# A change to a kernel

A Trainium2 kernel in Tile. Each change is traced through the code before it is run; then its result is given, and at the end why.

## The inputs

From the reference program:

~~~python
kernel_name = 'mk_adaln_ffn_d1_seqx_r2_4aee00'
~~~

The reference program's inputs, by name, type and shape:

~~~text
x: float32 [4, 1024, 1024]
fside_BxSxS_0: float32 [4, 1024, 1024]
cond_512: float32 [4, 256]
L0_cond_w: float32 [1024]
L0_cond_u: float32 [1024]
L0_ffn_w_r: float32 [1024]
L0_ffn_b_r: float32 []
L0_ffn_w1: float32 [1024, 4096]
L0_ffn_b1: float32 [4096]
L0_ffn_w2: float32 [4096, 1024]
L0_ffn_b2: float32 [1024]
~~~

## The kernel

This version passes the check below. Parts that the changes do not touch are left out, as marked.

~~~python
from contextlib import ExitStack
from itertools import chain
import numpy as np
import concourse.bass as bass
import concourse.tile as tile
from concourse import bass_isa, mybir
from concourse.masks import make_identity
from concourse._compat import with_exitstack
F32 = mybir.dt.float32
F16 = mybir.dt.float16
BF16 = mybir.dt.bfloat16
I32 = mybir.dt.int32
AF = mybir.ActivationFunctionType
ALU = mybir.AluOpType
AX = mybir.AxisListType
PSUM = bass.MemoryType.PSUM
DRAM = bass.MemoryType.DRAM
B, T, C, F, TD = 4, 1024, 1024, 4096, 256
K = T // 2
P = 128
NT = T // P
NC = C // P
NF = F // P
NS = K // P
G = 2
FG = NF // G
FAST, FAST1 = 2, 3
SEVEN = (1, 2, 6, 7, 5, 4, 3)
NP = FG // 2
E30 = float(np.exp(np.float32(30.0)))
@with_exitstack
def adaln_ffn(ctx, tc, x, f, cond, cw, cu, w_r, b_r, w1, b1, w2, b2, out):
    nc = tc.nc
    V, A, PE, PL, SP = nc.vector, nc.scalar, nc.tensor, nc.gpsimd, nc.sync
    const = ctx.enter_context(tc.tile_pool(name="const", bufs=1))
    sm = ctx.enter_context(tc.tile_pool(name="sm", bufs=2))
    dram = ctx.enter_context(tc.tile_pool(name="dram", bufs=1, space=DRAM))
    wpool = ctx.enter_context(tc.tile_pool(name="wpool", bufs=4))
    early = ExitStack()
    rawp = early.enter_context(tc.tile_pool(name="rawp", bufs=3, side="right"))
    first = ExitStack()
    pp1 = first.enter_context(tc.tile_pool(name="pp1", bufs=1))
    pp2 = first.enter_context(tc.tile_pool(name="pp2", bufs=2))
    pq = first.enter_context(tc.tile_pool(name="pq", bufs=1, space=PSUM))
    x_rows = x.rearrange("b t c -> (b t) c")
    out_rows = out.rearrange("b t c -> (b t) c")
    yscr = [dram.tile([T, C], F32, name=f"yscr{b}") for b in range(B)]
    w1s = [dram.tile([P, 4096], F16, name=f"w1s{i}") for i in range(16)]
    w2s = [dram.tile([P, 4096], F16, name=f"w2s{i}") for i in range(16)]
    w1t = [dram.tile([P, 4096], F16, name=f"w1t{i}") for i in range(16)]
    w2t = [dram.tile([P, 4096], F16, name=f"w2t{i}") for i in range(16)]
    ident = const.tile([P, P], F32, name="ident")
    make_identity(nc, ident)
    ones = const.tile([P, P], F32, name="ones")
    PL.memset(ones, 1.0)
    iota = const.tile([P, K], F16, name="iota")
    PL.iota(iota, pattern=[[1, K]], base=0, channel_multiplier=0, allow_small_or_imprecise_dtypes=True)
    tok = const.tile([P, NT], F16, name="tok")
    PL.iota(tok, pattern=[[P, NT]], base=0, channel_multiplier=1, allow_small_or_imprecise_dtypes=True)
    after = const.tile([P, T], mybir.dt.int8, name="after")
# ... lines 61 to 64 left out
    behind = const.tile([P, NT], F32, name="behind")
    PL.iota(behind, pattern=[[-P, NT]], base=T - 1, channel_multiplier=-1, allow_small_or_imprecise_dtypes=True)
    one = const.tile([P, 1], F16, name="one")
    PL.memset(one, 1.0)
    ngd = const.tile([P, 2], F32, name="ngd")
    PL.memset(ngd[:, 0:1], -1e-8)
    PL.memset(ngd[:, 1:2], 1e-8)
    junk_a = const.tile([P, T], BF16, name="junk_a")
    junk_v = const.tile([P, K], BF16, name="junk_v")
    cols = const.tile([P, NF + 2 * NC], F32, name="cols")
# ... lines 75 to 77 left out
    small = pp1.tile([NF + 2 * NC, P], F32, name="small")
    cnd = pp1.tile([P, B * TD // P], F32, name="cnd")
    own = const.tile([P, B], F32, name="own")
    wr_b = const.tile([P, C], F32, name="wr_b")
    b2_b = const.tile([P, C], F32, name="b2_b")
    br_b = const.tile([P, 1], F32, name="br_b")
    def small_inputs():
        A.dma_start(out=small[0:NF, :], in_=b1.rearrange("(a p) -> a p", p=P))
        A.dma_start(out=small[NF : NF + NC, :], in_=cw.rearrange("(a p) -> a p", p=P))
        A.dma_start(out=small[NF + NC : NF + 2 * NC, :], in_=cu.rearrange("(a p) -> a p", p=P))
        A.dma_start(out=cnd, in_=cond.rearrange("b (q t) -> (b q) t", t=B * TD // P))
        PL.affine_select(own, ones[:, 0:B], pattern=[[-P // B, B]], compare_op=ALU.is_ge, fill=0.0, base=0, channel_multiplier=1)
        PL.affine_select(own, own, pattern=[[P // B, B]], compare_op=ALU.is_gt, fill=0.0, base=P // B, channel_multiplier=-1)
    def wide_inputs():
        SP.dma_start(out=wr_b, in_=w_r.rearrange("(o c) -> o c", o=1).to_broadcast([P, C]))
        SP.dma_start(out=br_b, in_=b_r.rearrange("(o c) -> o c", o=1).to_broadcast([P, 1]))
    def step(gen):
        return next(gen, "end") if gen is not None else "end"
    def pow2_scale(dst, src, name, room=0):
        t = sm.tile([P, 1], I32, name=f"pw_t{name}", tag="pw_t")
        e = sm.tile([P, 2], I32, name=f"pw_e{name}", tag="pw_e")
        V.tensor_scalar(t, src.bitcast(I32), 23, None, ALU.logical_shift_right)
        V.tensor_scalar(t, t, 1, None, ALU.add)
        V.tensor_scalar(t, t, 1, None, ALU.logical_shift_right)
        V.tensor_scalar(e[:, 0:1], t, -1, 205 - room, ALU.mult, ALU.add)
        V.tensor_scalar(e[:, 1:2], t, 49 + room, None, ALU.add)
        V.tensor_scalar(dst.bitcast(I32), e, 23, None, ALU.logical_shift_left)
    def sum_all(dst, src):
        r = sm.tile([P, 1], F32, name="sa_r")
        V.tensor_reduce(r, src, AX.X, ALU.add)
        ps = pm.tile([P, 1], F32, name="sa_ps", tag="pm")
        PE.matmul(ps, ones, r, start=True, stop=True)
        V.tensor_copy(dst, ps)
    dec = const.tile([P, B, NC], F32, name="dec")
    gain = const.tile([P, B, NC], F32, name="gain")
    start = const.tile([P, B, NC], F32, name="start")
    ngc = const.tile([P, B], F32, name="ngc")
    b1n = const.tile([P, 1], F32, name="b1n")
    sums = []
    def first_sums():
        r = sm.tile([P, 2], F32, name="sa_r2", bufs=1)
        for i, (_, src) in enumerate(sums):
            V.tensor_reduce(r[:, i : i + 1], src, AX.X, ALU.add)
        yield
        ps = pq.tile([P, 2], F32, name="sa_ps2", tag="kps0")
        PE.matmul(ps, ones, r, start=True, stop=True)
        for i, (dst, _) in enumerate(sums):
            V.tensor_copy(dst, ps[:, i : i + 1])
    def decays():
        psm = pq.tile([P, NF + 2 * NC], F32, name="psm", tag="num")
        PE.transpose(psm, small, ident[0 : NF + 2 * NC, 0 : NF + 2 * NC])
        V.tensor_copy(cols, psm)
        part = const.tile([P, 1], F32, name="part")
        V.tensor_reduce(part, cnd, AX.X, ALU.add)
        V.tensor_scalar(own, own, part, None, ALU.mult)
        dw = const.tile([P, NC], F32, name="dw")
        A.activation(dw, wc, AF.Exp)
        A.activation(dw, dw, AF.Exp, scale=-1.0)
        yield
        csum = pq.tile([P, B], F32, name="csum", tag="den", bufs=2)
        PE.matmul(csum, ones, own, start=True, stop=True)
        tf = const.tile([P, B], F32, name="tf")
        A.activation(tf, csum, AF.Tanh, scale=0.5)
        dsc = const.tile([P, B], F32, name="dsc")
        V.tensor_scalar(dsc, tf, 0.25, 0.75, ALU.mult, ALU.add)
        for b in range(B):
            V.tensor_scalar(dec[:, b, :], dw, dsc[:, b : b + 1], None, ALU.mult)
            if b == 0:
                yield
        V.tensor_scalar(tf, tf, 0.5, 0.5, ALU.mult, ALU.add)
        V.tensor_scalar(ngc, tf, -0.1, -0.4, ALU.mult, ALU.add)
        b1s = sm.tile([P, 1], F32, name="b1s", bufs=1)
        A.activation(junk_a[:, 0:NF], b1c, AF.Square, accum_out=b1s)
        yield
        sums.append((b1n, b1s))
    def gains():
        d, c = dec.rearrange("p b n -> p (b n)"), gain.rearrange("p b n -> p (b n)")
        dn = sm.tile([P, B * NC], F32, name="dn", bufs=1)
        V.tensor_scalar(dn, d, 1.0, -1.0, ALU.subtract, ALU.mult)
        V.scalar_tensor_tensor(c, d, 1.0, dn, ALU.add, ALU.mult)
        V.tensor_scalar(c, c, 2.0**-40, None, ALU.max)
        V.reciprocal(dn, c)
        V.tensor_tensor(start.rearrange("p b n -> p (b n)"), d, dn, ALU.mult)
    w1r = w1.rearrange("(kc p) (i c) -> i p kc c", p=P, c=2 * P)
    w2r = w2.rearrange("(i a p) (h c) -> h i p a c", p=P, a=4, h=2)
    frob = [[const.tile([P, 1], F32, name=f"frob{k}{g}") for g in range(G)] for k in range(2)]
    wsc = [[const.tile([P, 2], F32, name=f"wsc{k}{g}") for g in range(G)] for k in range(2)]
    NCH = 16 // G
    def wload(k, i, name, q=SP, pool=None):
        raw = (pool or rawp).tile([P, 2048], F32, name=f"{name}{k}_{i}", tag="big" if pool else "raw")
        if k == 0:
            q.dma_start(out=raw.rearrange("p (a c) -> p a c", a=8), in_=w1r[i])
        else:
            q.dma_start(out=raw.rearrange("p (a c) -> p a c", a=4), in_=w2r[i % 2, i // 2])
        return raw
    def weight_stats(k, g):
        st = const.tile([P, NCH], F32, name=f"st{k}{g}")
        raws = [wload(k, g * NCH, "raws")]
        for i in range(NCH):
            yield
            if i + 1 < NCH:
                raws.append(wload(k, g * NCH + i + 1, "raws"))
            A.activation(raws[i], raws[i], AF.Square, accum_out=st[:, i : i + 1])
        yield
        if k + g == 0:
            sums.append((frob[k][g], st))
        else:
            sum_all(frob[k][g], st)
        yield
        pow2_scale(wsc[k][g], frob[k][g], f"w{k}{g}", room=1)
    def pin(ins):
        tc.keep_in_program_order(ins)
    state = [dict() for _ in range(B)]
    def cond_tile(b, ct):
        st = state[b]
        if ct == 0:
            st["scp"] = sm.tile([P, NT, NC // 2], F32, name="scp")
            st["sqp"] = sm.tile([P, NC], F32, name="sqp")
        even = ct % 2 == 0
        cs2 = slice(ct // 2 * 2 * P, (ct // 2 + 1) * 2 * P)
        cs = slice(ct * P, (ct + 1) * P)
        db_ = dec[:, b, ct : ct + 1].to_broadcast([P, T])
        v = {}
        def pair(t):
            return t.rearrange("p n a c -> p n (a c)")
        def load():
            v["fk"] = cp2.tile([P, NT, P], F32, name="fk", tag="fk")
            SP.dma_start(out=v["fk"], in_=f[b].rearrange("(n p) c -> p n c", p=P)[:, :, cs])
            if even:
                st["xs"] = cp2.tile([P, NT, 2, P], F32, name="xs")
                SP.dma_start(out=pair(st["xs"]), in_=x[b].rearrange("(n p) c -> p n c", p=P)[:, :, cs2])
            v["xs"] = st["xs"]
            v["y"] = v["xs"][:, :, ct % 2, :]
        def s0():
            v["kps"] = kps = pc.tile([P, T], F32, name="kps", tag="pc")
            for n in range(NT):
                PE.transpose(kps[:, n * P : (n + 1) * P], v["fk"][:, n, :], ident)
        def exps():
            v["ek"] = cp1.tile([P, T], F32, name="ek")
            v["eu"] = cp1.tile([P, T], F32, name="eu")
            pin(A.activation(v["ek"], v["kps"], AF.Exp))
            pin(A.activation(v["eu"], v["kps"], AF.Exp, bias=uc[:, ct : ct + 1]))
        def s1():
            V.tensor_scalar(v["ek"], v["ek"], E30, gain[:, b, ct : ct + 1], ALU.min, ALU.mult)
            v["ekv"] = cp1.tile([P, T], F32, name="ekv")
            V.tensor_tensor(v["ekv"], v["ek"], v["kps"], ALU.mult)
            v["euv"] = cp1.tile([P, T], F32, name="euv")
            V.scalar_tensor_tensor(v["euv"], v["eu"], E30, v["kps"], ALU.min, ALU.mult)
            if even:
                SP.dma_start(out=out[b].rearrange("(n p) c -> p n c", p=P)[:, :, cs2], in_=pair(v["xs"]))
        def fore(to, src):
            v[to] = z = cp1.tile([P, T], F32, name=to)
            V.tensor_tensor_scan(z, db_, v[src], 0.0, ALU.mult, ALU.add)
            v["z" + to] = z0 = sm.tile([P, 1], F32, name="z0", bufs=4)
            V.tensor_scalar(z0, z[:, T - 1 : T], start[:, b, ct : ct + 1], None, ALU.mult)
        def back(to):
            z = v[to]
            V.tensor_tensor_scan(z[:, ::-1], db_, z[:, ::-1], v["z" + to], ALU.mult, ALU.add)
        def s2():
            fore("df", "ek")
            fore("nf", "ekv")
        def s3():
            back("nf")
        def s4():
            back("df")
            df = v["df"]
            V.scalar_tensor_tensor(df, v["eu"], E30, df, ALU.min, ALU.add)
        def relu():
            v["r0"] = r0 = cp1.tile([P, T], F32, name="r0")
            pin(A.activation(r0, v["df"], AF.Relu, bias=ngd[:, 0:1]))
        def ln():
            pin(A.activation(v["r0"], v["r0"], AF.Ln, bias=ngd[:, 1:2]))
        def recip():
            r0 = v["r0"]
            pin(A.activation(r0, r0, AF.Exp, scale=-1.0))
        def s4b():
            V.tensor_tensor(v["nf"], v["nf"], v["euv"], ALU.add)
        def s5():
            df, nf, r0 = v["df"], v["nf"], v["r0"]
            V.scalar_tensor_tensor(df, df, 1e-8, r0, ALU.max, ALU.mult)
            V.scalar_tensor_tensor(nf, nf, ngc[:, b : b + 1], r0, ALU.mult, ALU.mult)
            V.scalar_tensor_tensor(nf, df, 2.0, nf, ALU.subtract, ALU.mult)
        def s6():
            v["qps"] = qps = pc.tile([P, NT, P], F32, name="qps", tag="pc")
            for n in range(NT):
                PE.transpose(qps[:, n, :], v["nf"][:, n * P : (n + 1) * P], ident)
            A.activation(v["y"], v["y"], AF.Tanh, scale=0.5)
        def s7():
            y = v["y"]
            V.scalar_tensor_tensor(y, y, 1.0, v["qps"], ALU.add, ALU.mult)
            if not even:
                y2 = pair(v["xs"])
                for n in range(NT):
                    V.scalar_tensor_tensor(
                        junk_v[:, n % 2 * 2 * P : (n % 2 + 1) * 2 * P], y2[:, n, :], 1.0, wr_b[:, cs2], ALU.mult, ALU.mult,
                        accum_out=st["scp"][:, n, ct // 2 : ct // 2 + 1],
                    )
            A.activation(junk_a[:, 0:T].rearrange("p (n c) -> p n c", c=P), y, AF.Square, accum_out=st["sqp"][:, ct : ct + 1])
        def s8():
            if not even:
                SP.dma_start(out=yscr[b].rearrange("(n p) c -> p n c", p=P)[:, :, cs2], in_=pair(v["xs"]))
        v.update(load=load, s0=s0, exps=exps, s1=s1, s2=s2, s3=s3, s4=s4, relu=relu, ln=ln, recip=recip, s4b=s4b, s5=s5, s6=s6, s7=s7, s8=s8)
        return v
    def cond_steps(b):
        tiles = [cond_tile(b, ct) for ct in range(NC)]
# ... lines 283 to 298 left out
        for i in range(NC + 1):
            t = tiles[i] if i < NC else None
            p = tiles[i - 1] if i else None
            if t:
                if i + 1 < NC:
                    tiles[i + 1]["load"]()
                t["s1"]()
                yield
            if p:
                p["s5"]()
            yield
            if p:
                p["s6"]()
            if t:
                t["s2"]()
                yield
                t["s4"]()
                yield
                t["s3"]()
            if p:
                p["s7"]()
            yield
            if p:
                p["s8"]()
            if t:
                t["s4b"]()
                exps(t, tiles[i + 1] if i + 1 < NC else None)
                yield
    def first_tile(ct):
        b = 0
        st = state[0]
        cs = slice(ct * P, (ct + 1) * P)
        d = dec[:, 0, ct : ct + 1]
        db_ = d.to_broadcast([P, T])
        v = {}
        def scores(count):
            for _ in range(min(count, len(st["todo"]))):
                y, w, acc = st["todo"].pop(0)
                at = len(st["todo"]) % 2 * 2 * P
                V.scalar_tensor_tensor(junk_v[:, at : at + y.shape[-1]], y, 1.0, w, ALU.mult, ALU.mult, accum_out=acc)
        def load():
            v["fk"] = pp2.tile([P, NT, P], F32, name="fk0")
            (A if ct == 1 else SP).dma_start(out=v["fk"], in_=f[b].rearrange("(n p) c -> p n c", p=P)[:, :, cs])
        def loadx():
            v["xs"] = pp2.tile([P, NT, P], F32, name="xs0", bufs=3)
            (A if ct < 2 else SP).dma_start(out=v["xs"], in_=x[b].rearrange("(n p) c -> p n c", p=P)[:, :, cs])
        def s0():
            v["kps"] = kps = pq.tile([P, T], F32, name="kps0")
            for n in range(NT):
                PE.transpose(kps[:, n * P : (n + 1) * P], v["fk"][:, n, :], ident)
            v["ek"] = pp2.tile([P, T], F32, name="ek0")
            A.activation(v["ek"], kps, AF.Exp)
            if ct == 0:
                V.tensor_scalar(v["ek"], v["ek"], E30, None, ALU.min)
        def s0b():
            v["eu"] = pp2.tile([P, T], F32, name="eu0")
            A.activation(v["eu"], v["kps"], AF.Exp, bias=uc[:, ct : ct + 1])
            if ct % 2 == 0:
                st["y"] = pp2.tile([P, NT, 2, P], F32, name="y0", bufs=3)
            v["pair"] = st["y"].rearrange("p n a c -> p n (a c)")
            v["y"] = st["y"][:, :, ct % 2, :]
            A.activation(v["y"], v["xs"], AF.Tanh, scale=0.5)
            if ct > 1:
                PL.tensor_scalar(v["ek"], v["ek"], E30, None, ALU.min)
                PL.tensor_scalar(v["eu"], v["eu"], E30, None, ALU.min)
        def scan2(fw, bw, src):
            v[fw] = pp2.tile([P, T], F32, name=fw + "0")
            V.tensor_tensor_scan(v[fw], db_, v[src], 0.0, ALU.mult, ALU.add)
            v[bw] = pp2.tile([P, T + 1], F32, name=bw + "0")
            V.memset(v[bw][:, T : T + 1], 0.0)
            V.tensor_tensor_scan(v[bw][:, 0:T][:, ::-1], db_, v[src][:, ::-1], 0.0, ALU.mult, ALU.add)
        def sums(name, fw, bw, last):
            v[name] = ps = pq.tile([P, NT, P], F32, name=name, bufs=2 if name == "den" else 1)
            for n in range(NT):
                sl = slice(n * P, (n + 1) * P)
                PE.matmul(ps[:, n, :], v[fw][:, sl], ident, start=True, stop=False)
                PE.matmul(ps[:, n, :], v[bw][:, n * P + 1 : (n + 1) * P + 1], v["dg"], start=False, stop=False)
                PE.matmul(ps[:, n, :], v[last][:, sl], ident, start=False, stop=True)
        def s1():
            v["ekv"] = pp1.tile([P, T], F32, name="ekv0")
            if ct == 1:
                V.tensor_scalar(v["ek"], v["ek"], E30, None, ALU.min)
            V.tensor_tensor(v["ekv"], v["ek"], v["kps"], ALU.mult)
            if ct < 2:
                V.tensor_scalar(v["eu"], v["eu"], E30, None, ALU.min)
            v["euv"] = pp2.tile([P, T], F32, name="euv0")
            V.tensor_tensor(v["euv"], v["eu"], v["kps"], ALU.mult)
            SP.dma_start(out=out[b].rearrange("(n p) c -> p n c", p=P)[:, :, cs], in_=v["xs"])
        def s2():
            v["dg"] = dg = pp2.tile([P, P], F32, name="dg0")
            V.tensor_scalar(dg, ident, d, None, ALU.mult)
            scan2("df", "bb", "ek")
            scan2("nf", "nb", "ekv")
            sums("den", "df", "bb", "eu")
        def s2b():
            sums("num", "nf", "nb", "euv")
        def s3():
            v["r0"] = r0 = pp1.tile([P, NT, P], F32, name="r00")
            A.preload_act_table_set("natural_log_exp_and_others")
            A.activation(r0, v["den"], AF.Relu, bias=ngd[:, 0:1])
            A.activation(r0, r0, AF.Ln, bias=ngd[:, 1:2])
            A.activation(r0, r0, AF.Exp, scale=-1.0)
        def s4():
            r0 = v["r0"]
            v["e"] = e = pp1.tile([P, NT, P], F32, name="e0")
            V.scalar_tensor_tensor(e, v["den"], 1e-8, r0, ALU.max, ALU.mult)
            scores(2)
        def s4b():
            r0, y, e = v["r0"], v["y"], v["e"]
            V.scalar_tensor_tensor(r0, v["num"], ngc[:, b : b + 1], r0, ALU.mult, ALU.mult)
            scores(1)
            V.scalar_tensor_tensor(e, e, 2.0, r0, ALU.subtract, ALU.mult)
            scores(1)
            V.scalar_tensor_tensor(y, y, 1.0, e, ALU.add, ALU.mult)
            SP.dma_start(out=yscr[b].rearrange("(n p) c -> p n c", p=P)[:, :, cs], in_=y)
        def s5():
            y, ws = v["y"], cs
            col = ct // 2 if ct < NC - 2 else ct - NC // 2 + 1
            if ct % 2 and ct < NC - 2:
                y, ws = v["pair"], slice((ct - 1) * P, (ct + 1) * P)
            if ct % 2 or ct >= NC - 2:
                for n in range(NT):
                    st["todo"].append((y[:, n, :], wr_b[:, ws], st["scp"][:, n, col : col + 1]))
            A.activation(junk_a[:, 0:T].rearrange("p (n c) -> p n c", c=P), v["y"], AF.Square, accum_out=st["sqp"][:, ct : ct + 1])
        v.update(load=load, loadx=loadx, s0=s0, s0b=s0b, s1=s1, s2=s2, s2b=s2b, s3=s3, s4=s4, s4b=s4b, s5=s5, scores=scores)
        return v
    def first_cond(extra, later):
        st = state[0]
        st["scp"] = sm.tile([P, NT, NC // 2 + 1], F32, name="scp0", bufs=1)
        st["sqp"] = sm.tile([P, NC], F32, name="sqp")
        st["todo"] = []
        tiles = [first_tile(ct) for ct in range(NC)]
        A.preload_act_table_set("exp_and_others")
        tiles[0]["load"]()
        small_inputs()
        tiles[0]["loadx"]()
        tiles[1]["load"]()
        tiles[1]["loadx"]()
        step(later)
        tiles[0]["s0"]()
        step(later)
        tiles[0]["s0b"]()
        wide_inputs()
        for i in range(NC):
            if i + 2 < NC:
                tiles[i + 2]["load"]()
                tiles[i + 2]["loadx"]()
            tiles[i]["s1"]()
            if i:
                tiles[i - 1]["s3"]()
            else:
                step(extra)
            if i + 1 < NC:
                tiles[i + 1]["s0"]()
                tiles[i + 1]["s0b"]()
            if i:
                tiles[i - 1]["s2b"]()
            if i < NC - 1:
                step(extra)
            tiles[i]["s2"]()
            if i == 0:
                step(later)
            if i > 1:
                tiles[i - 2]["s5"]()
            if i:
                tiles[i - 1]["s4"]()
                tiles[i - 1]["s4b"]()
        step(extra)
        tiles[-1]["s3"]()
        tiles[-1]["s2b"]()
        tiles[-2]["s5"]()
        tiles[-2]["scores"](8)
        step(extra)
        step(later)
        both = first_sums()
        step(both)
        tiles[-1]["s4"]()
        step(both)
        tiles[-1]["s4b"]()
        tiles[-1]["s5"]()
        tiles[-1]["scores"](12)
        SP.dma_start(out=b2_b, in_=b2.rearrange("(o c) -> o c", o=1).to_broadcast([P, C]))
    def topk_steps(b):
        st = state[b]
        sc = sm.tile([P, NT], F32, name="sc")
        V.tensor_reduce(sc, st["scp"], AX.X, ALU.add)
        V.tensor_scalar(sc, sc, br_b, None, ALU.add)
        m = sm.tile([P, 1], F32, name="m")
        V.tensor_reduce(m, st["sqp"], AX.X, ALU.add)
        st["ma"] = ma = sm.tile([P, 1], F32, name="ma")
        PL.partition_all_reduce(ma, m, P, bass_isa.ReduceOp.max)
        sps = pc.tile([P, T], F32, name="sps", tag="pc")
        for n in range(NT):
            PE.transpose(sps[:, n * P : (n + 1) * P], sc[:, n : n + 1].to_broadcast([P, P]), ident)
        st["ysc"] = ysc = sm.tile([P, 2], F32, name="ysc")
        pow2_scale(ysc, ma, f"y{b}", room=2 if b >= FAST1 else 0)
        if b >= FAST1:
            bts = xp.tile([P, 4, T], F16, name="bts", tag="big")
            ysels = xp.tile([P, 2, C], F32, name="ysels", tag="big")
        yield
        rk = pm.tile([P, NT], F32, name="rk", tag="pm")
        won = sm.tile([P, NT], F32, name="won")
        for n in range(NT):
            lo = n * P
            bt = cp2.tile([P, T], F16, name="bt", bufs=3) if b < FAST1 else bts[:, n % 4, :]
            V.scalar_tensor_tensor(
                bt[:, lo:T], sps[:, lo:T], sc[:, n : n + 1], after[:, 0 : T - lo], ALU.is_le, ALU.mult,
                accum_out=won[:, n : n + 1],
            )
            for i in range(n, NT):
# ... lines 509 to 512 left out
            if n % 4 == 3:
                yield
        V.tensor_tensor(won, behind, won, ALU.subtract)
        rank = sm.tile([P, NT], F32, name="rank")
        V.tensor_tensor(rank, rk, won, ALU.add)
        ips = pm.tile([P, NS], F32, name="ips", tag="pm")
        for n in range(NT):
            if n % 2 == 0:
                hots = cp2.tile([P, T], F16, name="hots", tag="bt", bufs=3) if b < FAST1 else bts[:, n // 2, :]
# ... lines 522 to 528 left out
        st["idx"] = idx = sm.tile([P, NS], I32, name="idx")
        V.tensor_copy(idx, ips)
        st["idg"] = idg = sm.tile([P, NS], I32, name="idg", bufs=3)
        V.tensor_scalar(idg, ips, float(b * T), None, ALU.add)
        ysel = [None] * NS
        def gather(s):
            if b == 0:
                ysel[s] = ffn.tile([P, C], F32, name=f"ysel{s}", tag=f"xb{s}")
            else:
                ysel[s] = cp2.tile([P, C], F32, name=f"ysel{s}", tag="fk") if b < FAST1 else ysels[:, s % 2, :]
            PL.indirect_dma_start(
                out=ysel[s], out_offset=None, in_=yscr[b],
                in_offset=bass.IndirectOffsetOnAxis(ap=idx[:, s : s + 1], axis=0),
                bounds_check=T - 1, oob_is_err=False,
            )
        ahead = NS if b == 0 else 2
        for s in range(ahead):
            gather(s)
        yield
        yield
        st["xT"] = xT = ffn.tile([P, NC, 2, K], F16, name="xT")
        if b >= FAST1:
            x32 = [xp.tile([P, 4, K], F32, name=f"x32{h}", tag="big") for h in range(2)]
            st["xS"] = xS = xp.tile([P, NC, 2, K], F16, name="xS", bufs=1)
        for s in range(NS):
            for h in range(2):
                ps = pm.tile([P, 4, P], F32, name="xps", tag="pm")
# ... lines 556 to 559 left out
                lo = xT[:, h * 4 : h * 4 + 4, 1, s * P : (s + 1) * P]
                A.activation(hi, ps, AF.Copy, scale=st["ysc"][:, 0:1])
                V.scalar_tensor_tensor(lo, ps, st["ysc"][:, 0:1], hi, ALU.mult, ALU.subtract)
                if b >= FAST1:
                    A.activation(x32[h][:, :, s * P : (s + 1) * P], ps, AF.Copy)
            if s + ahead < NS:
                gather(s + ahead)
            yield
        if b >= FAST1:
            for h in range(2):
                a11, a21, a12, a22 = x32[h].rearrange("p (m a) (t c) -> a t p m c", a=2, t=2).rearrange("a t p m c -> (a t) p m c")
                left_sums(a22, a11, a21, a12, a11, a12, a21, a22)
                for q in range(2):
                    src = x32[h][:, 2 * q : 2 * q + 2, :]
                    hi, lo = [xS[:, 4 * h + 2 * q : 4 * h + 2 * q + 2, i, :] for i in range(2)]
                    A.activation(hi, src, AF.Copy, scale=st["ysc"][:, 0:1])
                    V.scalar_tensor_tensor(lo, src, st["ysc"][:, 0:1], hi, ALU.mult, ALU.subtract)
                    yield
    def base_load(b):
        st = state[b]
        st["xb"] = []
        for s in range(NS):
            t = ffn.tile([P, C], F32, name=f"xb{s}")
            PL.indirect_dma_start(
                out=t, out_offset=None, in_=x_rows,
                in_offset=bass.IndirectOffsetOnAxis(ap=st["idg"][:, s : s + 1], axis=0),
                bounds_check=B * T - 1, oob_is_err=False,
            )
            st["xb"].append(t)
    def base_bias(b, s):
        t = state[b]["xb"][s]
        pin(V.tensor_tensor(t, t, b2_b, ALU.add))
    def h_scale(b, g):
        st = state[b]
        hb = sm.tile([P, 1], F32, name="hb")
        V.tensor_scalar(hb, st["ma"], frob[0][g], b1n, ALU.mult, ALU.add)
        V.tensor_scalar(hb, hb, 2.0, None, ALU.mult)
        hsc = sm.tile([P, 2], F32, name="hsc", bufs=3)
        pow2_scale(hsc, hb, f"h{b}{g}", room=2 if b >= FAST else 0)
        iv1 = sm.tile([P, 1], F32, name="iv1", bufs=3)
        V.tensor_tensor(iv1, st["ysc"][:, 1:2], wsc[0][g][:, 1:2], ALU.mult)
        st["hsc"], st["iv1"] = hsc, iv1
    order = []
    for b in range(B):
        for g in range(G):
            if b < FAST1:
                order += [(0, g * NCH + i) for i in range(NCH)]
            else:
                order += [(3, (g * NCH + i, t)) for i in range(0, NCH, 2) for t in range(4)]
            if b < FAST:
                order += [(1, (g * NCH // 2 + i) * 2 + h) for h in range(2) for i in range(NCH // 2)]
            else:
                order += [(2, (g, p, q)) for p in SEVEN for q in range(2)]
    NO = 2 * 16
    wt_of = {}
    def fetch(n, q=SP):
        if n >= len(order) or n in wt_of:
            return
        k, i = order[n]
        if n < NO:
            wt_of[n] = [wload(k, i, "raw", q), None]
            return
        wt = wpool.tile([P, 2, 2048], F16, name=f"w{n}", tag="w")
        if k < 2:
            SP.dma_start(out=wt.rearrange("p a c -> p (a c)"), in_=(w1s, w2s)[k][i])
        elif k == 3:
            i, t = i
            src, q = ((w1s, (0, 2)), (w1t, (1, 3)), (w1t, (0, 2)), (w1s, (3,)))[t]
            for x in range(2):
                part = src[i + x].rearrange("p (q r) -> p q r", q=4)[:, q[0] : q[-1] + 1 : 2]
                dst = wt.rearrange("p a (x r) -> p a x r", x=2)[:, 0 : len(q), x]
                SP.dma_start(out=dst, in_=part)
        else:
            g, p, q = i
            src, h, a = {1: (w2s, 0, 0), 2: (w2s, 0, 1), 3: (w2s, 1, 1), 4: (w2t, 0, 1), 5: (w2t, 0, 0), 6: (w2t, 1, 1), 7: (w2t, 1, 0)}[p]
            dst = wt.rearrange("p i (r c) -> i p r c", c=512)
            for j in range(2):
                part = src[(g * NCH // 2 + q * 2 + j) * 2 + h].rearrange("p (r a c) -> a p r c", a=2, c=512)
                SP.dma_start(out=dst[j], in_=part[a])
        wt_of[n] = [None, wt]
    converted = set()
    def split(k, wt, raw, scale, part):
        if k == 0:
            qs = slice(2 * part, 2 * part + 2)
# ... lines 644 to 653 left out
    def convert(n, part):
        if n >= NO or (n, part) in converted:
            return
        converted.add((n, part))
        k, i = order[n]
        if part == 0:
            wt_of[n][1] = wpool.tile([P, 2, 2048], F16, name=f"w{k}_{i}", tag="w")
        raw, wt = wt_of[n]
        split(k, wt, raw, wsc[k][i // NCH][:, 0:1], part)
    def right_sums(b11, b12, b21, b22):
        for out, x, y in ((b11, b12, b11), (b12, b22, b12), (b22, b22, b11), (b21, b21, b22)):
            V.tensor_tensor(out, x, y, ALU.subtract)
            yield
    def left_sums(s1, s2, s3, s4, a11, a12, a21, a22):
        for out, x, y, op in (
            (s1, a21, a22, ALU.add), (s3, a11, a21, ALU.subtract), (s2, s1, a11, ALU.subtract), (s4, a12, s2, ALU.subtract),
        ):
            V.tensor_tensor(out, x, y, op)
    def combine1_steps(tiles, stage=None):
        for i in tiles:
            raw = wload(0, i, "rawt", pool=stage)
            yield
            q = raw.rearrange("p (m q c) -> q p m c", m=4, q=4)
            yield from right_sums(*q)
            wt = stage.tile([P, 2, 2048], F16, name=f"vt{i}", tag="big") if stage else wpool.tile([P, 2, 2048], F16, name=f"vt{i}", tag="w")
            for part in range(2):
                split(0, wt, raw, wsc[0][i // NCH][:, 0:1], part)
                yield
            SP.dma_start(out=w1t[i], in_=wt.rearrange("p a c -> p (a c)"))
    def combine_steps():
        for i in range(NCH):
            raws = [wload(1, 2 * i + h, "rawt") for h in range(2)]
            yield
            (b11, b21), (b12, b22) = [r.rearrange("p (m a c) -> a p m c", m=2, a=2) for r in raws]
            yield from right_sums(b11, b12, b21, b22)
            for h in range(2):
                wt = wpool.tile([P, 2, 2048], F16, name=f"wt{i}{h}", tag="w")
                for part in range(2):
                    split(1, wt, raws[h], wsc[1][2 * i // NCH][:, 0:1], part)
                    yield
                SP.dma_start(out=w2t[2 * i + h], in_=wt.rearrange("p a c -> p (a c)"))
    def store(n):
        if 0 <= n < NO:
            k, i = order[n]
            SP.dma_start(out=(w1s, w2s)[k][i], in_=wt_of[n][1].rearrange("p a c -> p (a c)"))
    def l1_slot(b, g, n, j, fl):
        st = state[b]
# ... lines 701 to 703 left out
        ps = pm.tile([P, K], F32, name="l1", tag="pm")
# ... lines 705 to 713 left out
        if b < FAST:
            ht = ffn.tile([P, 2, K], F16, name=f"h{fl}")
            st["hs"].append(ht)
            h32 = h32p.tile([P, K], F32, name="h32")
        else:
            if not odd:
                st["h2"] = h32p.tile([P, 2, K], F32, name="h2", tag="h32")
            h2 = st["h2"]
            h32 = h2[:, odd, :]
        def act():
            A.activation(h32, ps, AF.Gelu_apprx_tanh, bias=b1c[:, fc : fc + 1], scale=iv1)
            if b < FAST:
                A.activation(ht[:, 0, :], h32, AF.Copy, scale=hsc[:, 0:1])
        def dve():
            V.scalar_tensor_tensor(ht[:, 1, :], h32, hsc[:, 0:1], ht[:, 0, :], ALU.mult, ALU.subtract)
        if b < FAST:
            return [("a", act), ("v", dve)]
        return [("a", act)] + ([("v", lambda: left_operands(b, k, h2, hsc))] if odd else [])
    def left_operands(b, k, h2, hsc):
        a11, a12, a21, a22 = h2[:, 0, 0:256], h2[:, 1, 0:256], h2[:, 0, 256:512], h2[:, 1, 256:512]
        sums = h32p.tile([P, 4, 256], F32, name="hsum", bufs=1)
        t0 = ffn.tile([P, 2, 2, 256], F16, name="t0", tag=f"h{k}")
        t1 = ffn.tile([P, 2, 2, 256], F16, name="t1", tag=f"h{NP + k}")
        t2 = hx.tile([P, 2, 2, 256], F16, name=f"t2{k}")
        t3 = hx.tile([P, 2, 1, 256], F16, name=f"t3{k}")
        for t, src in ((t0, h2[:, :, 0:256]), (t3, h2[:, 1:2, 256:512]), (t1, sums[:, 0:2, :]), (t2, sums[:, 2:4, :])):
            if t is t1:
                left_sums(*[sums[:, i, :] for i in range(4)], a11, a12, a21, a22)
            A.activation(t[:, 0], src, AF.Copy, scale=hsc[:, 0:1])
            V.scalar_tensor_tensor(t[:, 1], src, hsc[:, 0:1], t[:, 0], ALU.mult, ALU.subtract)
        state[b]["ops"].append({1: (t0, 0), 2: (t0, 1), 3: (t2, 1), 4: (t3, 0), 5: (t1, 0), 6: (t1, 1), 7: (t2, 0)})
    def couple_steps(b, g, i, n):
        st = state[b]
        xT, xS, hsc, iv1 = st["xT"], st["xS"], st["hsc"], st["iv1"]
        h2 = xp.tile([P, 2, 2, K], F32, name="h2c", tag="big")
        lo, hi = slice(0, 256), slice(256, 512)
        left = {1: (xT, 0, lo), 2: (xT, 1, lo), 4: (xT, 1, hi), 5: (xS, 1, hi), 6: (xS, 0, lo), 7: (xS, 0, hi), 3: (xS, 1, lo)}
        right = {1: (0, 0), 2: (0, 1), 6: (1, 1), 7: (1, 0), 5: (2, 0), 4: (2, 1), 3: (3, 0)}
        banks = {}
        def gelu(x, e, cs, src=None):
            fc = 2 * (i + x) + e
            dst = h2[:, x, e, cs]
            A.activation(dst, dst if src is None else src, AF.Gelu_apprx_tanh, bias=b1c[:, fc : fc + 1], scale=iv1)
        def after(p, x, acc):
            h = h2[:, x]
            if p in (1, 6, 7):
                A.activation(h[:, int(p == 7), lo if p == 1 else hi], acc, AF.Copy)
            elif p in (2, 5, 4):
                dst = h[:, int(p == 5), lo if p == 2 else hi]
                V.tensor_tensor(dst, acc, dst, ALU.add)
                if p == 5:
                    gelu(x, 1, hi)
                if p == 4:
                    gelu(x, 0, slice(0, 512))
            else:
                gelu(x, 1, lo, acc)
                left_operands(b, i % NCH + x, h, hsc)
        for p in SEVEN:
            src, par, cs = left[p]
            t, slot = right[p]
            bank = {1: 0, 6: 0, 5: 0, 3: 0, 2: 1, 7: 2, 4: 2}[p]
            wt = wt_of[n + t][1].rearrange("p a (x r) -> p (a x) r", x=2)
            again = p not in (1, 2, 7)
            for x in range(2):
                if not again:
                    banks[bank, x] = pm.tile([P, 512], F32, name=f"l1_{bank}", tag="pm")
                acc = banks[bank, x][:, 0:256]
                w = wt[:, 2 * slot + x].rearrange("p (l m c) -> l m p c", l=2, m=4)
                for m in range(4):
                    xm = src[:, 2 * m + par]
                    PE.matmul(acc, w[0, m], xm[:, 0, cs], start=not again and m == 0, stop=False, skip_group_check=again)
                    PE.matmul(acc, w[0, m], xm[:, 1, cs], start=False, stop=False, skip_group_check=again)
                    PE.matmul(acc, w[1, m], xm[:, 0, cs], start=False, stop=m == 3, skip_group_check=again)
                yield [("v", lambda p=p, x=x, acc=acc: after(p, x, acc))]
    def seven_steps(b, n):
        st = state[b]
        iv2 = st["iv2"]
        banks = {}
        lo, hi = slice(0, 512), slice(512, 1024)
        xb = st["xb"]
        def mm(p, q, tb, pairs):
            wt = wt_of[n[p, q]][1].rearrange("p i (l m c) -> p l i m c", l=2, m=2)
            chain_ = {1: 0, 6: 0, 5: 0, 3: 0, 2: 1, 7: 2, 4: 2}[p]
            if p in (1, 2, 7) and (chain_, tb) not in banks:
                banks[chain_, tb] = pm.tile([P, 512], F32, name=f"acc{chain_}", tag="pm")
            acc = banks[chain_, tb]
            for m in pairs:
                t, o = st["ops"][q * 4 + m][p]
                ss = slice(tb * P, (tb + 1) * P)
                first = p in (1, 2, 7) and q + m == 0
                last = q * 4 + m == NP - 1
# ... lines 805 to 808 left out
                PE.matmul(acc, t[:, 1, o, ss], hi, start=False, stop=last, skip_group_check=again)
            return acc
        def read(acc, dsts):
            def go():
                for s, cs in dsts:
                    V.scalar_tensor_tensor(xb[s][:, cs], acc, iv2, xb[s][:, cs], ALU.mult, ALU.add)
            return go
        to = {1: (0, lo), 2: (0, lo), 6: (2, lo), 7: (2, hi), 5: (2, hi), 4: (2, lo), 3: (0, hi)}
        for p in SEVEN:
            for q in range(2):
                for tb in range(2):
                    acc = mm(p, q, tb, range(4))
                    s, cs = to[p]
                    yield [("f", read(acc, [(s + tb, cs)]))] if q else []
    def l2_slot(b, g, n, i, half, j):
        st = state[b]
        hs = st["hs"]
        wt = wt_of[n][1].rearrange("p l (a c) -> p l a c", a=4)
        last_i = i == NCH // 2 - 1
        for s in (2 * j, 2 * j + 1):
            if i == 0:
                st["acc"][s] = pm.tile([P, 512], F32, name="acc", tag="pm")
            acc = st["acc"][s]
            ss = slice(s * P, (s + 1) * P)
            for a in range(4):
                ht = hs[4 * i + a]
# ... lines 835 to 837 left out
        if not last_i:
            return None
        iv2, hsl = st["iv2"], slice(half * 512, (half + 1) * 512)
        pairs = [(st["xb"][s], st["acc"][s]) for s in (2 * j, 2 * j + 1)]
        def fin():
            for xb, acc in pairs:
                V.scalar_tensor_tensor(xb[:, hsl], acc, iv2, xb[:, hsl], ALU.mult, ALU.add)
        return fin
    def scatter(b, s):
        st = state[b]
        ins = PL.indirect_dma_start(
            out=out_rows, out_offset=bass.IndirectOffsetOnAxis(ap=st["idg"][:, s : s + 1], axis=0),
            in_=st["xb"][s], in_offset=None, bounds_check=B * T - 1, oob_is_err=False,
        )
        for other in st["scat"]:
            tc.declare_no_dep(ins.ins, other.ins, reason="the ranks are a permutation: no two slots hold the same token")
        st["scat"].append(ins)
    stats = weight_stats(0, 0)
    with tc.manual_schedule():
        later = decays()
        first_cond(stats, later)
        first.close()
        pc = ctx.enter_context(tc.tile_pool(name="pc", bufs=1, space=PSUM))
        pm = ctx.enter_context(tc.tile_pool(name="pm", bufs=6, space=PSUM))
        ffn = ctx.enter_context(tc.tile_pool(name="ffn", bufs=1))
        h32p = ctx.enter_context(tc.tile_pool(name="h32p", bufs=2))
        conds = ExitStack()
        cp1 = conds.enter_context(tc.tile_pool(name="cp1", bufs=1))
        cp2 = conds.enter_context(tc.tile_pool(name="cp2", bufs=2))
        stats2 = weight_stats(1, 0)
        step(stats2)
        fetch(0)
        fetch(1)
        for n, _ in enumerate(topk_steps(0)):
            if n == 0:
                step(stats)
            if n == 3:
                h_scale(0, 0)
                for p in range(3):
                    convert(p // 2, p % 2)
                fetch(2, PL)
        stats = stats2
    tc.no_sync_barrier()
    gains()
    later = []
    n = -1
    prep = None
    xp = None
    def last_cond_done():
        nonlocal xp, prep
        conds.close()
        xp = ctx.enter_context(tc.tile_pool(name="xp", bufs=5, reuse_waits="tile"))
        return
        yield
    for b in range(B):
        st = state[b]
        st["acc"] = [None] * NS
        st["scat"] = []
        if b == FAST:
            early.close()
            hx = ctx.enter_context(tc.tile_pool(name="hx", bufs=1, side="right", reuse_waits="tile"))
        base_load(b)
        nxt = None
        if b + 1 < B:
            nxt = chain(cond_steps(b + 1), last_cond_done() if b + 2 == B else (), topk_steps(b + 1))
        if b == FAST - 1:
            prep = chain(combine_steps(), combine1_steps(range(NCH)))
        s = 0
        s0 = 20 if b >= FAST1 else 3
        pace = {"l1": (8, 8, 5, 99)[b], "l2": 99, "l7": 3, "lc": 99}
        for g in range(G):
            st["hs"], st["ops"] = [], []
            seven = None
            if b < FAST1:
                work = [("l1", i, j, 0) for i in range(NCH) for j in range(2)]
            else:
                work = [("lc", i, j, 0) for i in range(0, NCH, 2) for j in range(14)]
            first2 = len(work)
            if b < FAST:
                work += [("l2", i, j, h) for h in range(2) for i in range(NCH // 2) for j in range(2)]
            else:
                work += [("l7", p, q, tb) for p in range(7) for q in range(2) for tb in range(2)]
            for w, (kind, i, j, half) in enumerate(work):
# ... lines 921 to 926 left out
                if w == first2:
                    st["iv2"] = sm.tile([P, 1], F32, name="iv2")
                    V.tensor_tensor(st["iv2"], st["hsc"][:, 1:2], wsc[1][g][:, 1:2], ALU.mult)
                acts, dves = [q for q in later if q[0] == "a"], [q for q in later if q[0] == "v"]
                fins = [q for q in later if q[0] == "f"]
                later = []
                for q in acts + fins:
                    q[1]()
# ... lines 935 to 938 left out
                if kind == "l1":
                    later += l1_slot(b, g, n, j, 2 * i + j)
                elif kind == "lc":
                    if j == 0:
                        couple = couple_steps(b, g, g * NCH + i, n)
                    later += next(couple)
                elif kind == "l2":
                    fin = l2_slot(b, g, n, i, half, j)
                    if fin:
                        later.append(("f", fin))
                else:
                    if w == first2:
                        seven = seven_steps(b, {(p, q): n + 2 * k + q for k, p in enumerate(SEVEN) for q in range(2)})
                    later += next(seven)
                if b == 0:
                    convert(n + 1, j)
                    if j == 1:
                        store(n)
                    if s in (15, 31):
                        stats = weight_stats(*((0, 1) if s == 15 else (1, 1)))
                        step(stats)
                    elif s % 3 != 2 or s in (29, 44):
                        step(stats)
                if nxt is not None and w % pace[kind] != 2:
                    step(nxt)
                for q in dves:
                    q[1]()
                for _ in range((2 if s < 48 else 1) if b < FAST1 or kind == "l7" else 0):
                    step(prep)
                if s0 <= s < s0 + NS:
                    base_bias(b, s - s0)
                if g == 0 and w == len(work) - 2:
                    h_scale(b, 1)
                    if b >= FAST1:
                        while step(prep) != "end":
                            pass
                if g == 1 and w == len(work) - 1 and b + 1 < B:
                    while step(nxt) != "end":
                        pass
                    while step(prep) != "end":
                        pass
                    if b + 2 == B:
                        prep = combine1_steps(range(NCH, 2 * NCH), xp)
                    h_scale(b + 1, 0)
                s += 1
        for q in later:
            q[1]()
        later = []
        for q in range(NS):
            scatter(b, (q + 2) % NS if b >= FAST else q)
_INS = [
# ... lines 990 to 992 left out
_OUTS = [((4, 1024, 1024), 'float32')]
def kernel(**inputs):
# ... lines 995 to 1001 left out
    for name in _INS:
# ... lines 1003 to 1006 left out
        args.append(nc.dram_tensor(f"in_{name}_dram", a.shape, _mybir.dt.from_np(a.dtype), kind="ExternalInput").ap())
    for i, (shape, dtype) in enumerate(_OUTS):
        dt = _mybir.dt.from_np(_np.dtype(dtype))
        args.append(nc.dram_tensor(f"out_{i}_dram", shape, dt, kind="ExternalOutput").ap())
    with _tile.TileContext(nc) as tc:
        adaln_ffn(tc, *args)
    r = _run(nc, [arrays], core_ids=[0])
    got = tuple(r.results[0][f"out_{i}_dram"] for i in range(len(_OUTS)))
    return got[0]
~~~

## The check

Each version is built for the chip and then run in the instruction-level simulator with its race detector on. The run must end, and the outputs must be finite and agree with the reference within bounds. A version can fail by a data race, a semaphore race, a deadlock, NaN or inf, wrong values, a read of memory that it has not written, or a refusal by the build. The simulator fills memory that was never written with NaN and refuses most reads of bytes that still belong to an earlier tile. Tile gives a tile its slot at its first write; tiles of one tag take their slots in the order in which the code first writes them, while other ready work may be reordered; a deadlock over slots is found when the kernel is built.

## Change 1, to the kernel above

~~~diff
--- before.py
+++ after.py
@@ -170,20 +170,28 @@
         else:
             q.dma_start(out=raw.rearrange("p (a c) -> p a c", a=4), in_=w2r[i % 2, i // 2])
         return raw
-    def weight_stats(k, g):
-        st = const.tile([P, NCH], F32, name=f"st{k}{g}")
-        raws = [wload(k, g * NCH, "raws")]
-        for i in range(NCH):
+    def weight_stats(groups):
+        chunks = [(k, g, i) for k, g in groups for i in range(NCH)]
+        raw = wload(chunks[0][0], chunks[0][1] * NCH, "raws")
+        for n, (k, g, i) in enumerate(chunks):
             yield
-            if i + 1 < NCH:
-                raws.append(wload(k, g * NCH + i + 1, "raws"))
-            A.activation(raws[i], raws[i], AF.Square, accum_out=st[:, i : i + 1])
-        yield
-        if k + g == 0:
-            sums.append((frob[k][g], st))
-        else:
-            sum_all(frob[k][g], st)
-        yield
+            if i == 0:
+                st = const.tile([P, NCH], F32, name=f"st{k}{g}")
+            cur = raw
+            if n + 1 < len(chunks):
+                k1, g1, i1 = chunks[n + 1]
+                raw = wload(k1, g1 * NCH + i1, "raws")
+            A.activation(cur, cur, AF.Square, accum_out=st[:, i : i + 1])
+            if i < NCH - 1:
+                continue
+            if k + g == 0:
+                sums.append((frob[k][g], st))
+            else:
+                yield
+                sum_all(frob[k][g], st)
+                yield
+                weight_scale(k, g)
+    def weight_scale(k, g):
         pow2_scale(wsc[k][g], frob[k][g], f"w{k}{g}", room=1)
     def pin(ins):
         tc.keep_in_program_order(ins)
@@ -331,6 +339,11 @@
         d = dec[:, 0, ct : ct + 1]
         db_ = d.to_broadcast([P, T])
         v = {}
+        cs2 = slice(ct // 2 * 2 * P, (ct // 2 + 1) * 2 * P)
+        def rows(a):
+            return a[b].rearrange("(n p) c -> p n c", p=P)
+        def wide(t):
+            return t.rearrange("p n a c -> p n (a c)")
         def scores(count):
             for _ in range(min(count, len(st["todo"]))):
                 y, w, acc = st["todo"].pop(0)
@@ -340,8 +353,13 @@
             v["fk"] = pp2.tile([P, NT, P], F32, name="fk0")
             (A if ct == 1 else SP).dma_start(out=v["fk"], in_=f[b].rearrange("(n p) c -> p n c", p=P)[:, :, cs])
         def loadx():
-            v["xs"] = pp2.tile([P, NT, P], F32, name="xs0", bufs=3)
-            (A if ct < 2 else SP).dma_start(out=v["xs"], in_=x[b].rearrange("(n p) c -> p n c", p=P)[:, :, cs])
+            if ct % 2 == 0:
+                st["xs"] = pp2.tile([P, NT, 2, P], F32, name="xs0")
+            v["xs"] = st["xs"]
+            if ct < 2:
+                A.dma_start(out=v["xs"][:, :, ct, :], in_=rows(x)[:, :, cs])
+            elif ct % 2 == 0:
+                SP.dma_start(out=wide(v["xs"]), in_=rows(x)[:, :, cs2])
         def s0():
             v["kps"] = kps = pq.tile([P, T], F32, name="kps0")
             for n in range(NT):
@@ -355,9 +373,12 @@
             A.activation(v["eu"], v["kps"], AF.Exp, bias=uc[:, ct : ct + 1])
             if ct % 2 == 0:
                 st["y"] = pp2.tile([P, NT, 2, P], F32, name="y0", bufs=3)
-            v["pair"] = st["y"].rearrange("p n a c -> p n (a c)")
+            v["pair"] = wide(st["y"])
             v["y"] = st["y"][:, :, ct % 2, :]
-            A.activation(v["y"], v["xs"], AF.Tanh, scale=0.5)
+            if ct < 2:
+                A.activation(v["y"], v["xs"][:, :, ct, :], AF.Tanh, scale=0.5)
+            elif ct % 2 == 0:
+                A.activation(v["pair"], wide(v["xs"]), AF.Tanh, scale=0.5)
             if ct > 1:
                 PL.tensor_scalar(v["ek"], v["ek"], E30, None, ALU.min)
                 PL.tensor_scalar(v["eu"], v["eu"], E30, None, ALU.min)
@@ -383,7 +404,8 @@
                 V.tensor_scalar(v["eu"], v["eu"], E30, None, ALU.min)
             v["euv"] = pp2.tile([P, T], F32, name="euv0")
             V.tensor_tensor(v["euv"], v["eu"], v["kps"], ALU.mult)
-            SP.dma_start(out=out[b].rearrange("(n p) c -> p n c", p=P)[:, :, cs], in_=v["xs"])
+            if ct % 2:
+                SP.dma_start(out=rows(out)[:, :, cs2], in_=wide(v["xs"]))
         def s2():
             v["dg"] = dg = pp2.tile([P, P], F32, name="dg0")
             V.tensor_scalar(dg, ident, d, None, ALU.mult)
@@ -410,7 +432,10 @@
             V.scalar_tensor_tensor(e, e, 2.0, r0, ALU.subtract, ALU.mult)
             scores(1)
             V.scalar_tensor_tensor(y, y, 1.0, e, ALU.add, ALU.mult)
-            SP.dma_start(out=yscr[b].rearrange("(n p) c -> p n c", p=P)[:, :, cs], in_=y)
+            if ct >= NC - 2:
+                SP.dma_start(out=rows(yscr)[:, :, cs], in_=y)
+            elif ct % 2:
+                SP.dma_start(out=rows(yscr)[:, :, cs2], in_=v["pair"])
         def s5():
             y, ws = v["y"], cs
             col = ct // 2 if ct < NC - 2 else ct - NC // 2 + 1
@@ -453,7 +478,7 @@
                 tiles[i + 1]["s0b"]()
             if i:
                 tiles[i - 1]["s2b"]()
-            if i < NC - 1:
+            for _ in range(2 if 0 < i < NC - 1 else i == 0):
                 step(extra)
             tiles[i]["s2"]()
             if i == 0:
@@ -852,7 +877,7 @@
         for other in st["scat"]:
             tc.declare_no_dep(ins.ins, other.ins, reason="the ranks are a permutation: no two slots hold the same token")
         st["scat"].append(ins)
-    stats = weight_stats(0, 0)
+    stats = weight_stats([(0, 0), (0, 1), (1, 0), (1, 1)])
     with tc.manual_schedule():
         later = decays()
         first_cond(stats, later)
@@ -864,19 +889,16 @@
         conds = ExitStack()
         cp1 = conds.enter_context(tc.tile_pool(name="cp1", bufs=1))
         cp2 = conds.enter_context(tc.tile_pool(name="cp2", bufs=2))
-        stats2 = weight_stats(1, 0)
-        step(stats2)
         fetch(0)
         fetch(1)
         for n, _ in enumerate(topk_steps(0)):
             if n == 0:
-                step(stats)
+                weight_scale(0, 0)
             if n == 3:
                 h_scale(0, 0)
                 for p in range(3):
                     convert(p // 2, p % 2)
                 fetch(2, PL)
-        stats = stats2
     tc.no_sync_barrier()
     gains()
     later = []
@@ -954,10 +976,7 @@
                     convert(n + 1, j)
                     if j == 1:
                         store(n)
-                    if s in (15, 31):
-                        stats = weight_stats(*((0, 1) if s == 15 else (1, 1)))
-                        step(stats)
-                    elif s % 3 != 2 or s in (29, 44):
+                    if s < 13 or s % 5 in (0, 2):
                         step(stats)
                 if nxt is not None and w % pace[kind] != 2:
                     step(nxt)
~~~

### Trace

1. The hunks in order.
 - (a) `weight_stats(groups)` becomes one generator over 32 chunks, and `weight_scale` is split out. It touches `rawp` tag "raw" (3 slots), `st`, `sums`, `frob` and `wsc`.
 - (b) `first_tile` gains `cs2`, `rows` and `wide`.
 - (c) `loadx`: `xs0` becomes `[P, NT, 2, P]`, with 2 slots instead of 3 half-size ones. Pair 0 comes as two ACT DMAs, later pairs as one SP DMA.
 - (d) `s0b`: Tanh over a whole pair at even `ct >= 2`.
 - (e) `s1`: the `out` store is per pair, at odd `ct`.
 - (f) `s4b`: the `yscr` store is per pair, except `ct` 6 and 7.
 - (g) `first_cond`: two stats steps for i = 1..6.
 - (h) One generator for all groups; `stats2` is dropped, and `weight_scale(0, 0)` is called in the topk loop.
 - (i) The step rule in the b = 0 loop becomes `s < 13 or s % 5 in (0, 2)`.

2. Stats steps inside `first_cond`. At i = 0 there is the `else` step plus `range(True)`, so 2. i = 1..6 give 12, i = 7 gives `range(False)`, and two follow the loop: 16 in all. Step 1 loads chunk 0 and yields; step m squares chunk m-2 and loads chunk m-1. Step 9 squares chunk 7 and, as `k + g == 0`, appends `(frob[0][0], st)` with no extra yield. Step 16 squares chunk 14 and loads chunk 15.

3. Does `first_sums` see exactly two entries for `r` of `[P, 2]`? `frob[0][0]` is appended at step 9. The fourth `step(later)`, just before `both = first_sums()`, appends `b1n`. No other group appends, since each of those takes the `else`. The second `step(both)` writes `frob[0][0]`, and only afterwards does topk n = 0 call `weight_scale(0, 0)`. `h_scale(0, 0)` and the converts come at n = 3, so `wsc[0][0]` is written before its first read.

4. Is `st` right across groups? It is made at `i == 0`: chunk 8 makes `st01`, chunks 8..14 fill columns 0..6, and chunk 15 fills column 7 before `sum_all`. `cur = raw` is taken before `raw` is replaced, so each Square reads its own chunk's tile, not the one just loaded.

5. The b = 0 loop. Each group has 16 l1 and 16 l2 items, so s runs 0..63; the exact update of `n` is left out, but `convert(n + 1, j)` with `j == 1` storing shows two items per weight tile. With n = s // 2, the trips are:
 - s = 0: chunk 15, load 16.
 - s = 1: `sum_all(0,1)`.
 - s = 2: `weight_scale(0,1)`.
 - s = 3..10: chunks 16..23, with chunk 24 loaded at s = 10.
 - s = 11: `sum_all(1,0)`.
 - s = 12: `weight_scale(1,0)`.
 - s = 15, 17, 20, 22, 25, 27, 30, 32: chunks 24..31.
 - s = 35: `sum_all(1,1)`.
 - s = 37: `weight_scale(1,1)`.

6. Is every scale written before use? Order positions 8..15 need `wsc[1][0]`: `convert(8, 0)` is at s = 14, after s = 12. The `iv2` of g = 0 reads it at s = 16. Positions 16..23 need `wsc[0][1]`: s = 30, after s = 2. `h_scale(0, 1)` at s = 30 reads `frob[0][1]` from s = 1. Positions 24..31 need `wsc[1][1]`: s = 46, after s = 37. One trip less in the opening burst would move (1,0) to s = 15 and break it; the printed count is just enough.

7. Can the three raw slots lock? Entering topk, chunk 15, fetch 0 and fetch 1 hold them. Tile 0 is fully converted by p = 0 and p = 1 before `fetch(2, PL)`, so a slot is free. The old pending tile, chunk 0 of (1,0), held the same place. In the loop, a stats load may find three live tiles: the current chunk and two weight tiles. It waits for the Square of the current chunk, which needs only its own earlier DMA. The Square is written after that load but sits on ACT, while the load sits on SP, and depends on nothing in the load. At most one unread stats chunk stands between steps, also over s = 10..15. No cycle closes. In `first_cond`, chunk k+1 takes the slot of chunk k-2, whose Square is already earlier on ACT. The last raw is squared at s = 32 of b = 0, long before `early.close()`.

8. PSUM for the moved `sum_all`: s = 1, 11 and 35 are all l1 items, where the four l2 accumulators are not held. `pm` is assigned before the loop, and no `sum_all` runs inside `first_cond`: step 16 stops at chunk 14. One tile of six is taken, read by `V.tensor_copy` and freed.

9. `xs0` lifetimes. Pair 0 is written by two ACT DMAs into disjoint halves. `tiles[1]["loadx"]` takes `st["xs"]` before i = 0 makes the next tile with `tiles[2]["loadx"]`. At i = 1, `tiles[3]["loadx"]` takes that same pair. At i = 2, `ct` 4 reuses pair 0's slot; its readers are Tanh of 0 and 1 (issued by i = 0) and the `out` store in `s1` of `ct` 1 at i = 1, all earlier in program order. At i = 4, `ct` 6 follows the store of pair 1 at i = 3. Two slots therefore suffice without a wait on a later instruction.

10. Tanh pairs. For `ct` = 2, `s0b` at i = 1 writes both halves of a fresh `y0` from a fully loaded pair (columns 256..511). For `ct` = 3, `s0b` at i = 2 only takes half 1 of the same `st["y"]`, already written. `ct` = 6, 7 are alike. Is a third `y0` reuse early? The fourth tile is first written at i = 5 as before; the pair 0 store is at i = 2, and its eight scores queued at i = 3 drain four at i = 3 and four at i = 4.

11. Stores. `out`: odd `ct` 1, 3, 5, 7 cover all 1024 columns, with both halves loaded. `yscr`: pairs at 1, 3, 5 plus 6 and 7 singly cover all. For odd `ct`, the even half was finalised one iteration earlier, and nothing modifies `y` afterwards. `rows(yscr)` indexes the list with b = 0 and gives the DRAM tile; `wide` views are `[P, 8, 256]`, the same shape as the DRAM slice. The later gather from `yscr` is ordered through tracked DRAM tiles.

12. Space: `xs0` goes from 12 to 16 KiB. The visible first-phase pools are about 16 const, 32 `wpool`, 24 `rawp`, 12.5 `pp1`, 105 `pp2`, with a few for `sm`: near 195 KiB. The Trainium skill's SBUF page gives about 208 KiB usable, so there is room beyond 5 KiB. Operands: the wide Tanh is 2048 fp32 per partition, SBUF to SBUF, legal for ScalarE.

13. Weighing: no fault stands. The riskiest new access is `convert(8, 0)` reading `wsc[1][0]` at s = 14; `s < 13` closes it by writing it at s = 12. The next is reuse of the two `xs0` slots, closed by the store in odd `s1` before the next even `loadx`. The forecast is a pass, with residual doubt over the left-out fetch lines.

Verdict before the run: it passes the check (chance of passing: 90 in 100).

### Result

The version passed the check.

## Why change 1 passed

A near version deadlocked:

~~~text
DeadlockException: Deadlock detected!
Tile raw0_2_1309 (needed by I-1310, InstDMACopy from kernel.py::169) is waiting for a slot of tag 'raw' of pool 'rawp' (bufs=3); all of that tag's slots are held by raw0_1_1127, raws0_15_1071, raws1_0_1123.
If the tiles on a line above must be live at the same time, raise bufs= for their tag or give some of them another tag.
  line 1031, in kernel: with _tile.TileContext(nc) as tc:
~~~

From that version to this one (the hunks that bear on the fault; 3 others are left out):

~~~diff
--- before.py
+++ after.py
@@ -171,18 +171,26 @@
             q.dma_start(out=raw.rearrange("p (a c) -> p a c", a=4), in_=w2r[i % 2, i // 2])
         return raw
-    def weight_stats(k, g):
-        st = const.tile([P, NCH], F32, name=f"st{k}{g}")
-        raws = [wload(k, g * NCH, "raws")]
-        for i in range(NCH):
+    def weight_stats(groups):
+        chunks = [(k, g, i) for k, g in groups for i in range(NCH)]
+        raw = wload(chunks[0][0], chunks[0][1] * NCH, "raws")
+        for n, (k, g, i) in enumerate(chunks):
             yield
-            if i + 1 < NCH:
-                raws.append(wload(k, g * NCH + i + 1, "raws"))
-            A.activation(raws[i], raws[i], AF.Square, accum_out=st[:, i : i + 1])
-        yield
-        if k + g == 0:
-            sums.append((frob[k][g], st))
-        else:
-            sum_all(frob[k][g], st)
-        yield
+            if i == 0:
+                st = const.tile([P, NCH], F32, name=f"st{k}{g}")
+            cur = raw
+            if n + 1 < len(chunks):
+                k1, g1, i1 = chunks[n + 1]
+                raw = wload(k1, g1 * NCH + i1, "raws")
+            A.activation(cur, cur, AF.Square, accum_out=st[:, i : i + 1])
+            if i < NCH - 1:
+                continue
+            if k + g == 0:
+                sums.append((frob[k][g], st))
+            else:
+                yield
+                sum_all(frob[k][g], st)
+                yield
+                weight_scale(k, g)
+    def weight_scale(k, g):
         pow2_scale(wsc[k][g], frob[k][g], f"w{k}{g}", room=1)
     def pin(ins):
@@ -471,7 +479,6 @@
             if i:
                 tiles[i - 1]["s2b"]()
-            if i < NC - 1:
+            for _ in range(2 if 0 < i < NC - 1 else i == 0):
                 step(extra)
-                step(more)
             tiles[i]["s2"]()
             if i == 0:
@@ -488,5 +495,4 @@
         tiles[-2]["scores"](8)
         step(extra)
-        step(more)
         step(later)
         both = first_sums()
@@ -872,9 +878,8 @@
             tc.declare_no_dep(ins.ins, other.ins, reason="the ranks are a permutation: no two slots hold the same token")
         st["scat"].append(ins)
-    stats = weight_stats(0, 0)
+    stats = weight_stats([(0, 0), (0, 1), (1, 0), (1, 1)])
     with tc.manual_schedule():
         later = decays()
-        more = weight_stats(0, 1)
-        first_cond(stats, more, later)
+        first_cond(stats, later)
         first.close()
         pc = ctx.enter_context(tc.tile_pool(name="pc", bufs=1, space=PSUM))
@@ -885,11 +890,9 @@
         cp1 = conds.enter_context(tc.tile_pool(name="cp1", bufs=1))
         cp2 = conds.enter_context(tc.tile_pool(name="cp2", bufs=2))
-        stats2 = weight_stats(1, 0)
-        step(stats2)
         fetch(0)
         fetch(1)
         for n, _ in enumerate(topk_steps(0)):
             if n == 0:
-                step(stats)
+                weight_scale(0, 0)
             if n == 3:
                 h_scale(0, 0)
~~~

The tightest place is the `raw` tag, with `bufs=3`, around `fetch(2, PL)` inside `tc.manual_schedule()`. In the near version two generators each left a loaded chunk without its Square. `more` had been stepped eight times, so it had squared chunk 14 and loaded `raws0_15`. `step(stats2)` had loaded `raws1_0`. `raw0_1` was only half converted, because the loop stops at `convert(1, 0)`. Those are exactly the three holders the message names while `raw0_2` waits. Both Squares, and the second half of `raw0_1`, were written later than that load.

The passing version runs one generator over all four groups. `cur = raw` followed by a single `wload` leaves at most one unsquared chunk between steps, and `stats2` with its early `step` is gone. At `fetch(2, PL)` the live tiles are `raws0_15` and `raw0_1`. `raw0_0` has been converted in both parts, so its slot is free for `raw0_2`.

The rule that a tile waits for a free slot of its tag is stated by the message; such a wait deadlocks only where the holders' remaining reads or writes cannot run before the waiting load, since otherwise, as in step 7, no cycle closes.

The merged generator also has to deliver scales in time. `if s < 13 or s % 5 in (0, 2)` reaches `weight_scale(1, 0)` at s = 12, before `convert(8, 0)` at s = 14 reads `wsc[1][0]`.

On a chip. No chip run of this version is shown, and a pass in the simulator leaves that open.

The trace in hindsight. The forecast was right. One remark in step 6 does not hold as written. Step 7 decided it: it counted `raws0_15`, fetch 0 and fetch 1 as the three holders, freed tile 0's slot, and noted at most one unread stats chunk between steps, the property the near version lacks. The recounts agree: 16 stats steps in `first_cond`, `weight_scale(1,0)` at s = 12, 105 KiB in `pp2`. The pass settles for the build the slot question inside the loop; step 7 there and the advance of `n` in step 5 rested partly on left-out lines. Step 6 says that one trip less in the opening burst would move (1,0) to s = 15, but `s < 12` would change nothing, since 12 % 5 is 2 and s = 12 still steps. `s < 11`, which drops s = 11, would move `weight_scale(1, 0)` to s = 15, after `convert(8, 0)`; neither was run.

To carry over. When load-ahead generators sharing one small tag are started, merged or split, count each generator's loaded but unread tile together with half-converted ones at every later load, above all inside `tc.manual_schedule()`, and check that the new pace still writes each scale before its first read.
